# Expert input path: token rows scattered straight into expert order in DRAM and loaded by plain DMA, replacing the token-id scatter and row gathers

A Trainium2 kernel in raw Bass, reviewed for correctness before it was run.

## The reference

~~~python
import numpy as np
import jax
import jax.numpy as jnp
def _softmax(x, axis=-1):
    return jax.nn.softmax(x, axis=axis)
def _gelu(x):
    return jax.nn.gelu(x, approximate=True)
def _silu(x):
    return jax.nn.silu(x)
def _sigmoid(x):
    return jax.nn.sigmoid(x)
def _layernorm(x, axis=-1, eps=1e-05):
    m = jnp.mean(x, axis=axis, keepdims=True)
    v = jnp.var(x, axis=axis, keepdims=True)
    return (x - m) / jnp.sqrt(v + eps)
def _scatter_add(tgt, idx, src, axis=0):
    return tgt.at[idx].add(src)
def _segment_sum(src, seg, n):
    return jax.ops.segment_sum(src, seg, n)
kernel_name = 'mk_recurrent_d1_jaxref_r4_087aae'
def setup_inputs(seed: int=0):
    np.random.seed(seed)
    _w = jnp.asarray
    def _L0_attn_setup():
        import jax, jax.numpy as jnp
        import numpy as np
        import math
        EPS_LN = 1e-05
        SCALE = 16.0
        def layer_norm(x, g):
            mean = jnp.mean(x, axis=-1, keepdims=True)
            var = jnp.var(x, axis=-1, keepdims=True)
            return (x - mean) * jax.lax.rsqrt(var + EPS_LN) * g
        def l2norm(t):
            n = jnp.linalg.norm(t, axis=-1, keepdims=True)
            return t / jnp.maximum(n, 1e-12)
        key = jax.random.key(seed)
        ks = jax.random.split(key, 4)
        b, n, dim, h, dh = (4, 512, 256, 8, 64)
        inner = h * dh
        x = jax.random.normal(ks[0], (b, n, dim), dtype=jnp.float32)
        Wq = jax.random.normal(ks[1], (dim, inner), dtype=jnp.float32) * dim ** (-0.5)
        Wkv = jax.random.normal(ks[2], (dim, 2 * dh), dtype=jnp.float32) * dim ** (-0.5)
        Wout = jax.random.normal(ks[3], (inner, dim), dtype=jnp.float32) * inner ** (-0.5)
        norm_g = jnp.ones((dim,), dtype=jnp.float32)
        out_norm_g = jnp.ones((dim,), dtype=jnp.float32)
        return {'x': x, 'norm_g': norm_g, 'Wq': Wq, 'Wkv': Wkv, 'Wout': Wout, 'out_norm_g': out_norm_g}
    _L0_attn_in = _L0_attn_setup()
    def _L0_ffn_setup():
        import jax, jax.numpy as jnp
        import numpy as np
        TOP_K = 2
        CAP_FACTOR = 1.25
        def _gelu(x):
            return 0.5 * x * (1.0 + jnp.tanh(jnp.sqrt(2.0 / jnp.pi) * (x + 0.044715 * x ** 3)))
        key = jax.random.key(seed)
        ks = jax.random.split(key, 6)
        B, S, D, F, E = (4, 512, 256, 1024, 8)
        return {'hidden_states': jax.random.normal(ks[0], (B, S, D), dtype=jnp.float32), 'wr': jax.random.normal(ks[1], (E, D), dtype=jnp.float32) * 0.02, 'w1': jax.random.normal(ks[2], (E, D, F), dtype=jnp.float32) * 0.02, 'b1': jnp.zeros((E, F), dtype=jnp.float32), 'w2': jax.random.normal(ks[3], (E, F, D), dtype=jnp.float32) * 0.02, 'b2': jnp.zeros((E, D), dtype=jnp.float32)}
    _L0_ffn_in = _L0_ffn_setup()
    _d = {'L0_attn_x': _L0_attn_in['x'], 'L0_attn_norm_g': _L0_attn_in['norm_g'], 'L0_attn_Wq': _L0_attn_in['Wq'], 'L0_attn_Wkv': _L0_attn_in['Wkv'], 'L0_attn_Wout': _L0_attn_in['Wout'], 'L0_attn_out_norm_g': _L0_attn_in['out_norm_g'], 'L0_ffn_wr': _L0_ffn_in['wr'], 'L0_ffn_w1': _L0_ffn_in['w1'], 'L0_ffn_b1': _L0_ffn_in['b1'], 'L0_ffn_w2': _L0_ffn_in['w2'], 'L0_ffn_b2': _L0_ffn_in['b2']}
    _x0 = _d['L0_attn_x']
    _d['L0_attn_x'] = jax.random.normal(jax.random.fold_in(jax.random.key(seed), 1), (4, 2048, 256), dtype=_x0.dtype)
    del _x0
    return _d
def reference(L0_attn_x, L0_attn_norm_g, L0_attn_Wq, L0_attn_Wkv, L0_attn_Wout, L0_attn_out_norm_g, L0_ffn_wr, L0_ffn_w1, L0_ffn_b1, L0_ffn_w2, L0_ffn_b2):
    def _L0_attn_ref(x, norm_g, Wq, Wkv, Wout, out_norm_g):
        import jax, jax.numpy as jnp
        import numpy as np
        import math
        EPS_LN = 1e-05
        SCALE = 16.0
        def layer_norm(x, g):
            mean = jnp.mean(x, axis=-1, keepdims=True)
            var = jnp.var(x, axis=-1, keepdims=True)
            return (x - mean) * jax.lax.rsqrt(var + EPS_LN) * g
        def l2norm(t):
            n = jnp.linalg.norm(t, axis=-1, keepdims=True)
            return t / jnp.maximum(n, 1e-12)
        b, n, dim = x.shape
        h = 8
        dh = Wkv.shape[-1] // 2
        xn = layer_norm(x, norm_g)
        q = xn @ Wq
        kv = xn @ Wkv
        k, v = (kv[..., :dh], kv[..., dh:])
        q = q.reshape(b, n, h, dh).transpose(0, 2, 1, 3)
        q = q * SCALE
        q = l2norm(q)
        k = l2norm(k)
        rs = math.sqrt(SCALE)
        q = q * rs
        k = k * rs
        sim = jnp.einsum('bhid,bjd->bhij', q, k)
        attn = jax.nn.softmax(sim.astype(jnp.float32), axis=-1).astype(sim.dtype)
        out = jnp.einsum('bhij,bjd->bhid', attn, v)
        out = out.transpose(0, 2, 1, 3).reshape(b, n, h * dh)
        out = out @ Wout
        return layer_norm(out, out_norm_g)
    def _L0_ffn_ref(hidden_states, wr, w1, b1, w2, b2):
        import jax, jax.numpy as jnp
        import numpy as np
        TOP_K = 2
        CAP_FACTOR = 1.25
        def _gelu(x):
            return 0.5 * x * (1.0 + jnp.tanh(jnp.sqrt(2.0 / jnp.pi) * (x + 0.044715 * x ** 3)))
        B, S, D = hidden_states.shape
        E = wr.shape[0]
        x = hidden_states.reshape(-1, D)
        T = x.shape[0]
        logits = x @ wr.T
        vals, idx = jax.lax.top_k(logits, TOP_K)
        sparse = jnp.full((T, E), -jnp.inf, dtype=logits.dtype)
        sparse = sparse.at[jnp.arange(T)[:, None], idx].set(vals)
        gating = jax.nn.softmax(sparse, axis=-1)
        cap = max(8, int(max(1, T * TOP_K // E) * CAP_FACTOR))
        mask = (idx[:, :, None] == jnp.arange(E)).any(axis=1)
        pos = jnp.cumsum(mask.astype(jnp.int32), axis=0) - 1
        keep = mask & (pos < cap)
        slot = jnp.where(keep, pos, cap)
        e_grid = jnp.broadcast_to(jnp.arange(E)[None, :], (T, E))
        t_grid = jnp.broadcast_to(jnp.arange(T)[:, None], (T, E))
        dispatch = jnp.full((E, cap + 1), T, dtype=jnp.int32)
        dispatch = dispatch.at[e_grid, slot].set(t_grid)[:, :cap]
        x_pad = jnp.concatenate([x, jnp.zeros((1, D), x.dtype)], axis=0)
        g_pad = jnp.concatenate([gating, jnp.zeros((1, E), gating.dtype)], axis=0)
        xg = x_pad[dispatch]
        h = _gelu(jnp.einsum('ecd,edf->ecf', xg, w1) + b1[:, None, :])
        y = jnp.einsum('ecf,efd->ecd', h, w2) + b2[:, None, :]
        g = g_pad[dispatch, jnp.arange(E)[:, None]]
        wy = y * g[..., None]
        out = jax.ops.segment_sum(wy.reshape(-1, D), dispatch.reshape(-1), num_segments=T + 1)[:T]
        return out.reshape(B, S, D)
    x = L0_attn_x
    xn = _layernorm(x, axis=-1)
    s = _L0_attn_ref(xn, L0_attn_norm_g, L0_attn_Wq, L0_attn_Wkv, L0_attn_Wout, L0_attn_out_norm_g)
    g = _silu(_L0_ffn_ref(xn, L0_ffn_wr, L0_ffn_w1, L0_ffn_b1, L0_ffn_w2, L0_ffn_b2))
    x = x + s * g
    return x
_drawn_inputs = setup_inputs
def setup_inputs(seed=0):
    import zlib
    import numpy as np
    out = dict(_drawn_inputs(seed))
    spreads = {'L0_attn_norm_g': (1.0, 0.583),
     'L0_attn_out_norm_g': (1.0, 0.6),
     'L0_ffn_b1': (0.0, 0.573),
     'L0_ffn_b2': (0.0, 0.1)}
    factors = {}
    for name, (base, spread) in spreads.items():
        noise = np.random.default_rng([zlib.crc32(name.encode()), seed]).standard_normal(out[name].shape)
        drawn = base * np.exp(spread * noise) if base else spread * noise
        out[name] = jnp.asarray(drawn.astype(out[name].dtype))
    for name, factor in factors.items():
        out[name] = (out[name] * factor).astype(out[name].dtype)
    return out
~~~

## The kernel before

This version passed the check below.

Parts that the change does not touch are left out, as marked.

~~~python
from contextlib import ExitStack
import numpy as np
import concourse.bass as bass
from concourse import mybir
F32 = mybir.dt.float32
F16 = mybir.dt.float16
BF16 = mybir.dt.bfloat16
I32 = mybir.dt.int32
ALU = mybir.AluOpType
ACT = mybir.ActivationFunctionType
AX = mybir.AxisListType.X
P = 128
GT = 4
TOP_K = 2
EPS = 1e-5
SCALE = 16.0
MIN_NORM = 1e-12
BANK = 512
NP = 5
LAG = 4
S_TURN = 9
K_TURN = 9
Q_TURN = 11
O_TURN = 4
O_PROJECT = 7
POOL_EVERY = 5
# ... lines 27 to 51 left out
def build_program(nc, x, norm_g, Wq, Wkv, Wout, out_norm_g, wr, w1, b1, w2, b2, out):
    B, S, D = x.shape
    INNER = Wq.shape[1]
    DH = Wkv.shape[1] // 2
    H = INNER // DH
    E, _, F = w1.shape
    T = B * S
    NT = T // P
    GP = GT * P
    NG = NT // GT
    BG = S // GP
    KB = S // P
    DC = D // P
    FC = F // P
    IC = INNER // P
    CAP = max(8, int(max(1, T * TOP_K // E) * 1.25))
    CT = CAP // P
    ROWS = E * CAP
    VW = 2 * DH + 1
    W = 2 * DH
    NPAIR = KB // 2
    STEPS = H * NPAIR
    NSTEP = NG * STEPS
    NQ = CT // GT
    FG = E * NQ
    XG = 2 * BG - 1
    CUT = (XG + 1) * STEPS
    EARLY = (XG + 1) * GT
    assert DH == 64 and D == 256 and GP == BANK and CAP % GP == 0 and NT * E == BANK
    x_rows = x.rearrange("b s d -> (b s) d")
    out_rows = out.rearrange("b s d -> (b s) d")
    x_groups = x_rows.rearrange("(g j p) d -> g p j d", j=GT, p=P)
    x_tiles = x_rows.rearrange("(t p) d -> t p d", p=P)
    out_tiles = out_rows.rearrange("(t p) d -> t p d", p=P)
    xn_rows = nc.dram_tensor("xn_rows", [T, 2 * D], F16).ap()
    slot_token = nc.dram_tensor("slot_token", [ROWS + TOP_K * T, 1], I32).ap()
    expert_rows = nc.dram_tensor("expert_rows", [ROWS, D], F32).ap()
    attn_rows = nc.dram_tensor("attn_rows", [EARLY * P, D], F32).ap()
    xT_rows = nc.dram_tensor("xT_rows", [NG, P, 2 * DC, GP], F16).ap()
    xn_groups = xn_rows.rearrange("(g j p) d -> g p j d", j=GT, p=P)
    expert_tiles = expert_rows.rearrange("(e p j) d -> e p j d", p=P, j=CT)
    attn_tiles = attn_rows.rearrange("(t p) d -> t p d", p=P)
    PRE, POST = S_TURN + 33, 48
    slots = [("pre", i, 0) for i in range(PRE)]
    def attention_slots(first, end):
        for n in range(first, end + LAG):
            slots.append(("att", n if n < end else None, n - LAG if n - LAG >= first else None))
# ... lines 99 to 118 left out
    S_AT = [3 * g for g in range(BG)] + [base[0] + 24 * (g - BG) + 12 for g in range(BG, NG)]
    KV_AT = [S_TURN + 3 + 6 * g for g in range(BG)]
    KV_AT += [base[g - BG] + 38 for g in range(BG, NG)]
    Q_AT = [S_TURN + 3 + 6 * j for j in range(GT)]
    for t in range(GT, NT):
        Q_AT.append(base[t // GT - 1] + 16 * (t % GT))
    O_AT = []
# ... lines 126 to 133 left out
    C_AT = [base[XG + 1] + 20 + 13 * t if t < EARLY else O_AT[t] + 9 for t in range(NT)]
    C_ORDER = sorted(range(NT), key=lambda t: C_AT[t])
    C_SEQ = {t: i for i, t in enumerate(C_ORDER)}
    R_AT = S_AT[-1] + S_TURN + 6
    SCATTER_AT = R_AT + 44
    W_AT = [R_AT + 46, R_AT + 62] + [place["hidden", NQ * (e - 1), 0] + 14 for e in range(2, E)]
# ... lines 140 to 146 left out
    with ExitStack() as ctx:
        def sb(name, shape, dt):
            return ctx.enter_context(nc.sbuf_tensor(name, shape, dt))
        def sem(name):
            return ctx.enter_context(nc.semaphore(name))
        def flat(buf, dt):
            names = " ".join("abcd"[:len(buf.shape) - 1])
            return buf[tuple([slice(None)] * len(buf.shape))].rearrange(f"p {names} -> p ({names})").bitcast(dt)
        def cut(row, i, shape):
            n = int(np.prod(shape))
            piece = row[:, i * n:(i + 1) * n]
            return piece if len(shape) == 1 else piece.rearrange("p (a b) -> p a b", a=shape[0])
        pairs = [ctx.enter_context(nc.psum_tensor(f"pair{i}", [P, 2 * BANK], F32)) for i in range(2)]
        banks = [ctx.enter_context(nc.psum_tensor(f"bank{i}", [P, BANK], F32)) for i in range(4)]
# ... lines 161 to 163 left out
        ident32 = sb("ident32", [P, P], F32)
        ident16 = sb("ident16", [P, P], F16)
        identb = sb("identb", [P, P], BF16)
        upto = sb("upto", [P, P], BF16)
        onesb = sb("onesb", [P, P], BF16)
        minus_half = sb("minus_half", [P, H], F32)
        token_id = sb("token_id", [P, NT], I32)
        g_cols = sb("g_cols", [P, DC], F32)
        wrT = sb("wrT", [P, DC, E], F32)
        wr_parts = sb("wr_parts", [P, DC, 3, E], BF16)
        b1T = sb("b1T", [P, E * FC], F32)
        out_g = sb("out_g", [P, D], F32)
        wq_hi = sb("wq_hi", [P, DC, INNER], BF16)
# ... lines 177 to 182 left out
        rstd = sb("rstd", [P, NG, 2, GT], F32)
        half_rstd = sb("half_rstd", [P, NT], F32)
        logits = sb("logits", [P, NT, E], F32)
        gate = [sb(f"gate{k}", [P, NT], F32) for k in range(TOP_K)]
        scatter_to = [sb(f"scatter_to{k}", [P, NT], I32) for k in range(TOP_K)]
        gather_from = [sb(f"gather_from{k}", [P, NT], I32) for k in range(TOP_K)]
        slot_ids = sb("slot_ids", [P, E, CT], I32)
        s_xin = sb("s_xin", [P, GT, D], F32)
        s_hl = [sb(f"s_hl{i}", [P, GT, 2, D], F16) for i in range(2)]
        bn_s = sb("bn_s", [P, GT, 6], F32)
        var_s = sb("var_s", [P, 3, GT], F32)
        xT_out = sb("xT_out", [P, 2 * DC, GP], F16)
        c_work = [sb(f"c_work{i}", [P, 2 * D], F32) for i in range(2)]
        kv_f = sb("kv_f", [P, GT, W], F32)
        k_n = sb("k_n", [P, GT, DH], F32)
        k_small = sb("k_small", [P, 3, GT], F32)
        khl = sb("khl", [P, GT, 2, 2, DH], F16)
        q_f = sb("q_f", [P, H, DH], F32)
        q_n = sb("q_n", [P, H, DH], F32)
# ... lines 202 to 216 left out
        PAIR = 2 * BANK
# ... lines 218 to 228 left out
        xgT = [cut(flat(kT[1], F16), i, [2 * DC, GP]) for i in range(2)]
        b2_rows = [cut(flat(vhl_row[1], F32), i, [D]) for i in range(2)]
        y_got = [cut(flat(w1_lo[0], F32), i, [TOP_K, D]) for i in range(2)]
        x_again = [cut(flat(w1_lo[1], F32), i, [D]) for i in range(2)]
        res = [cut(flat(w1_lo[1], F32), 2 + i, [D]) for i in range(2)]
        early_x = [cut(flat(att[g // 2], F32), g % 2, [GT, D]) for g in range(BG)]
        start_f32, start_i32 = arena[:, 0:6144].bitcast(F32), arena[:, 6144:8192].bitcast(I32)
        wr_sb, b1_sb = start_f32[0:E, 0:D], start_f32[0:E * FC, D:D + P]
        zero_ids = start_i32[:, 0:ROWS // P]
        att_top = [flat(a, BF16).rearrange("p (j c t) -> p j c t", j=GT, t=2) for a in att]
        def x_of(g):
            return early_x[g] if g < BG else s_xin
        def xT_of(g):
            return xT[:, :, g * GP:(g + 1) * GP] if g < BG else xT_out[:, :, :]
        def work(buf, n):
# ... lines 244 to 251 left out
        m1, m2, best_key, dd, den, _, pk, kk = [vecs[:, i * NT:(i + 1) * NT] for i in range(8)]
        trash = [trash_v[:, k * NT:(k + 1) * NT] for k in range(TOP_K)]
        mask16 = work(w2_hl[1], 4)[3].bitcast(BF16).rearrange("p t e -> p (t e)")[:, 0:NT * E]
        params_loaded, pool_const, dve_const = sem("params_loaded"), sem("pool_const"), sem("dve_const")
        small_turned, small_copied = sem("small_turned"), sem("small_copied")
        raw_loaded = [sem(f"raw_loaded{i}") for i in range(2)]
        wr_split, wr_left = sem("wr_split"), sem("wr_left")
        weights_hi, weights_lo = sem("weights_hi"), sem("weights_lo")
        s_loaded, s_stat, s_aggr, s_var, s_inv, s_var2, s_rstd = [sem(n) for n in (
            "s_loaded", "s_stat", "s_aggr", "s_var", "s_inv", "s_var2", "s_rstd")]
        early_loaded = [sem(f"early_loaded{g}") for g in range(BG)]
        s_normed, s_hi, s_lo, s_turned, s_turned_copied, s_scored, s_logits = [sem(n) for n in (
            "s_normed", "s_hi", "s_lo", "s_turned", "s_turned_copied", "s_scored", "s_logits")]
# ... lines 265 to 276 left out
        o_lo, o_turned, oT_copied, o_projected, o_stat, o_aggr, o_var, o_rstd = [
            sem(n) for n in ("o_lo", "o_turned", "oT_copied", "o_projected", "o_stat", "o_aggr", "o_var", "o_rstd")]
        s_ready = sem("s_ready")
        s_moved = [sem(f"s_moved{i}") for i in range(3)]
        routed, route_iota, route_exp, route_counted = [sem(n) for n in (
            "routed", "route_iota", "route_exp", "route_counted")]
        ids_scattered, ids_zeroed, ids_loaded = sem("ids_scattered"), sem("ids_zeroed"), sem("ids_loaded")
        b2_loaded = [sem(f"b2_loaded{i}") for i in range(2)]
        x_gathered = [sem(f"x_gathered{i}") for i in range(2)]
        xg_turned, xgT_copied, hidden, gelued, h_cast, h_rest = [sem(n) for n in (
            "xg_turned", "xgT_copied", "hidden", "gelued", "h_cast", "h_rest")]
        expert_out, y_done = sem("expert_out"), sem("y_done")
        y_stored = [sem(f"y_stored{i}") for i in range(2)]
# ... lines 290 to 295 left out
        NPIECE = 3 + 4 * E
        PIECE_AT = [1, 2, 7] + [W_AT[e] + 3 * k for e in range(E) for k in range(4)]
# ... lines 298 to 329 left out
        N_ROUTE = {"prefer": 1, "base_row": 2, "trash0": 3, "trash1": 4, "gap": 16, "mask": 18, "total": 22,
# ... lines 331 to 333 left out
        def _(engine):
            pe, clock = Queue(engine), Clock()
            side = Ring(lent + side_banks)
            def small_transposes():
                bank, _ = side.take(small_copied, 2)
                where["small"] = bank
                pe.wait_ge(params_loaded, 64)
                pe.wait_ge(pool_const, 2)
                for c in range(DC):
                    nc.tensor.transpose(bank[:, c * E:(c + 1) * E], wr_sb[:, c * P:(c + 1) * P], ident32[0:E, 0:E])
                nc.tensor.transpose(bank[:, 64:64 + E * FC], b1_sb[:, :],
                                    ident32[0:E * FC, 0:E * FC]).then_inc(small_turned, 1)
                yield
            def statistics(g):
                X = xT_of(g)
                for half in range(2):
                    yield from clock.at(S_AT[g] + S_TURN + half)
                    bank, free = side.take(s_turned_copied, 2 * g + half + 1)
                    where["xT", g, half] = bank
                    if free:
                        pe.wait_ge(*free)
                    pe.wait_ge(s_lo, g + 1)
                    pe.wait_ge(dve_const, 5)
                    view = bank.bitcast(F16)
                    n = 0
                    for k in range(2):
                        for c in range(DC):
                            for j in range(2):
                                t = nc.tensor.transpose(view[:, n * P:(n + 1) * P],
# ... lines 363 to 371 left out
                pe.wait_ge(s_turned_copied, 2 * (g + 1))
                pe.wait_ge(wr_split, 3)
                for j in range(GT):
                    for kind, parts in ((0, 3), (1, 2)):
                        for c in range(DC):
                            at = j * 3 * E
                            t = nc.tensor.matmul(bank[:, at:at + parts * E], X[:, kind * DC + c, j * P:(j + 1) * P],
                                                 wr_parts[:, c, 0:parts, :].rearrange("p k e -> p (k e)"),
                                                 start=(j == 0 and kind == 0 and c == 0),
                                                 stop=(kind == 1 and c == DC - 1), skip_group_check=True)
                t.then_inc(s_scored, 1)
            def route():
                yield from clock.at(R_AT + 20)
                bank, free = side.take(routed, N_ROUTE["counted"])
                where["route"] = bank
                if free:
                    pe.wait_ge(*free)
                pe.wait_ge(dve_const, 5)
                pe.wait_ge(routed, N_ROUTE["mask"])
                nc.tensor.matmul(bank[:, :], onesb[:, :], mask16, start=True, stop=True).then_inc(route_counted, 1)
                pe.wait_ge(routed, N_ROUTE["total"])
                nc.tensor.matmul(bank[:, :], upto[:, :], mask16, start=True, stop=True).then_inc(route_counted, 1)
            def await_xT(g):
                if g < BG:
# ... lines 396 to 486 left out
            def scores(n):
# ... lines 488 to 491 left out
                if n == CUT:
                    pe.wait_ge(gelued, FG * FC)
                pe.wait_ge(exped, n - 1)
                for i in range(2):
                    kb = 2 * pr + i
# ... lines 497 to 501 left out
            def weigh(n):
                g, h, pr, hh = step(n)
                b, s, bank = g // BG, n % NP, acc_banks[hh % 2]
                V = vhl[b % 2]
                pe.wait_ge(exped, n + 1)
                pe.wait_ge(v_split, BG * b + 2 * pr // GT + 1)
                if n == CUT:
                    pe.wait_ge(y_done, FG * GT)
                if pr == 0:
                    pe.wait_ge(divided, hh - 1)
# ... lines 512 to 525 left out
                        cols = slice(i * BANK + qb * P, i * BANK + (qb + 1) * P)
                        t = nc.tensor.matmul(bank[:, at:at + DH + 1], p_lo[:, s, cols], V[:, kb, 0:DH + 1],
                                             start=False, stop=(kb == KB - 1), skip_group_check=True)
                t.then_inc(weighed, 1)
            def turn_gathered(fg):
                i = fg % 2
                pe.wait_ge(x_gathered[i], 16 * GT * (fg // 2 + 1))
                for half in range(2):
                    bank, free = side.take(xgT_copied, 2 * fg + half + 1)
                    where["xgT", fg, half] = bank
                    pe.wait_ge(*free)
                    view = bank.bitcast(F16)
                    n = 0
                    for k in range(2 * DC):
                        for j in range(2):
                            t = nc.tensor.transpose(view[:, n * P:(n + 1) * P],
                                                    xg[i][:, 2 * half + j, k * P:(k + 1) * P], ident16[:, :])
                            n += 1
                    t.then_inc(xg_turned, 1)
            def first_layer(fg, f):
                e, k = fg // NQ, fg * FC + f
                bank = lent[k % 4]
                pe.wait_ge(exped, CUT)
                pe.wait_ge(gelued, k - 3)
                pe.wait_ge(xgT_copied, 2 * (fg + 1))
# ... lines 551 to 553 left out
                for c in range(DC):
                    for w, kind in ((w1_hi, c), (w1_hi, DC + c), (w1_lo, c)):
                        t = nc.tensor.matmul(bank, w[e % 2][:, c, cols], xgT[fg % 2][:, kind, :],
                                             start=(n == 0), stop=(n == 3 * DC - 1))
                        n += 1
                t.then_inc(hidden, 1)
            def second_layer(fg, j):
                e, k = fg // NQ, fg * GT + j
                bank = acc_banks[j % 2]
                pe.wait_ge(h_rest, FC * (fg + 1))
                pe.wait_ge(divided, CUT // NPAIR)
                pe.wait_ge(y_done, k - 1)
# ... lines 566 to 595 left out
        def _(engine):
# ... lines 597 to 638 left out
            def prepare_kv(g):
# ... lines 640 to 651 left out
                if b == 3:
                    act.wait_ge(hidden, FG * FC)
                cast(kT[b % 2][:, :, gi * GP:(gi + 1) * GP], where["kT", g].bitcast(F16).rearrange(
                    "p (k c) -> p k c", k=2)).then_inc(kT_copied, 1)
            def prepare_q(t_id):
# ... lines 657 to 674 left out
                cast(qT[g % 2][:, :, j * P:(j + 1) * P], where["qT", t_id].bitcast(F16).rearrange(
                    "p (h c) -> p h c", h=H)).then_inc(qT_copied, 1)
            def project_out(t_id):
                yield from clock.at(O_AT[t_id] + O_TURN)
                act.wait_ge(o_turned, t_id + 1)
                act.wait_ge(o_projected, t_id)
                cast(oT[:, :, :], where["oT", t_id].bitcast(BF16).rearrange(
                    "p (k c) -> p k c", k=2 * IC)).then_inc(oT_copied, 1)
            def combine(t_id):
                i = C_SEQ[t_id]
                f, w = c_work[i % 2][:, 0:D], c_work[i % 2][:, D:2 * D]
                yield from clock.at(C_AT[t_id] + 8)
                act.wait_ge(y_gathered[i % 2], 16 * TOP_K * (i // 2 + 1))
                act.wait_ge(routed, N_ROUTE["all"])
                act.wait_ge(c_added, i - 1)
                nc.scalar.activation(f, y_got[i % 2][:, 0, :], ACT.Copy,
                                     scale=gate[0][:, t_id:t_id + 1]).then_inc(f_first, 1)
                yield from clock.at(C_AT[t_id] + 10)
                act.wait_ge(f_both, i + 1)
                nc.scalar.activation(w, f, ACT.Tanh, scale=0.5).then_inc(c_tanh, 1)
            def exponent(n):
                act.wait_ge(scored, n + 1)
                if n == 0:
                    act.wait_ge(small_turned, 1)
                    act.wait_ge(ids_zeroed, 16)
                if n == CUT:
                    act.wait_ge(expert_out, FG * GT)
                act.wait_ge(weighed, n - NP + 1)
                nc.scalar.activation(p_f32[:, n % NP, :], pairs[n % 2][:, :], ACT.Exp).then_inc(exped, 1)
            def copy_turned(fg):
                act.wait_ge(scored, CUT)
                act.wait_ge(hidden, FC * (fg - 1))
                for half in range(2):
                    act.wait_ge(xg_turned, 2 * fg + half + 1)
                    cast(xgT[fg % 2][:, :, half * 2 * P:(half + 1) * 2 * P],
                         where["xgT", fg, half].bitcast(F16).rearrange("p (k c) -> p k c", k=2 * DC)
                         ).then_inc(xgT_copied, 1)
            def gelu(fg, f):
                e, k = fg // NQ, fg * FC + f
                act.wait_ge(hidden, k + 1)
                act.wait_ge(h_rest, k - 1)
                act.wait_ge(small_copied, 2)
                nc.scalar.activation(h_f32[k % 2], lent[k % 4], ACT.Gelu_apprx_tanh,
                                     bias=b1T[:, e * FC + f:e * FC + f + 1]).then_inc(gelued, 1)
                act.wait_ge(gelued, k + 1)
                act.wait_ge(weighed, CUT)
                act.wait_ge(expert_out, GT * (fg - 1))
                cast(h_hi[fg % 2][:, f, :], h_f32[k % 2]).then_inc(h_cast, 1)
            def main(kind, a, b):
                if kind == "att":
# ... lines 725 to 733 left out
                combine(t) for t in C_ORDER])
        @block.vector
        def _(engine):
            dve, clock = Queue(engine), Clock()
            def constants():
                nc.vector.memset(minus_half[:, :], -0.5).then_inc(dve_const, 1)
                nc.vector.memset(zero_ids[:, :], 0).then_inc(dve_const, 1)
                nc.vector.memset(onesb[:, :], 1.0).then_inc(dve_const, 1)
                dve.wait_ge(pool_const, 2)
                nc.vector.tensor_copy(ident16[:, :], ident32[:, :]).then_inc(dve_const, 1)
                nc.vector.tensor_copy(identb[:, :], ident32[:, :]).then_inc(dve_const, 1)
                yield from clock.at(1)
                dve.wait_ge(small_copied, 1)
                nc.vector.tensor_copy(wr_parts[:, :, 0, :], wrT[:, :, :]).then_inc(wr_split, 1)
                for k in range(2):
                    dve.wait_ge(wr_split, k + 1)
                    nc.vector.tensor_tensor(wrT[:, :, :], wrT[:, :, :], wr_parts[:, :, k, :],
                                            ALU.subtract).then_inc(wr_left, 1)
                    dve.wait_ge(wr_left, k + 1)
                    nc.vector.tensor_copy(wr_parts[:, :, k + 1, :], wrT[:, :, :]).then_inc(wr_split, 1)
            def weights(p):
                yield from clock.at(PIECE_AT[p] + 2)
# ... lines 756 to 913 left out
            def prepare_kv(g):
# ... lines 915 to 917 left out
                V = vhl[b % 2][:, gi * GT:(gi + 1) * GT, :]
# ... lines 919 to 1006 left out
            def divide(hh):
# ... lines 1008 to 1013 left out
                if h == 0:
# ... lines 1015 to 1018 left out
                    if g == XG + 2:
                        for i in range(2):
                            dve.wait_ge(y_stored[i], 16 * FG // 2)
                nc.vector.tensor_tensor(att[g % 2][:, :, h, :], acc[:, :, 0:DH],
                                        oden[:, :, :].to_broadcast([P, GT, DH]), ALU.mult).then_inc(divided, 1)
            def low(n):
                dve.wait_ge(exped, n + 1)
                dve.wait_ge(weighed, n - NP + 1)
                nc.vector.tensor_tensor(p_lo[:, n % NP, :], p_f32[:, n % NP, :], p_top[:, n % NP, :, 1],
# ... lines 1028 to 1033 left out
            def sum_rows(fg, j):
# ... lines 1035 to 1037 left out
                dve.wait_ge(b2_loaded[e % 2], 16 * (e // 2 + 1))
                dve.wait_ge(o_turned, EARLY)
                dve.wait_ge(y_stored[fg % 2], 16 * (fg // 2))
                nc.vector.tensor_tensor(yout[fg % 2][:, j, :], acc_banks[j % 2][:, 0:D], b2_rows[e % 2],
# ... lines 1042 to 1055 left out
        def _(engine):
            pool, clock = Queue(engine), Clock()
            def constants():
                nc.gpsimd.memset(ident32[:, :], 0.0).then_inc(pool_const, 1)
                pool.wait_ge(pool_const, 1)
                nc.gpsimd.affine_select(out=ident32[:, :], in_=ident32[:, :], compare_op=ALU.not_equal, fill=1.0,
                                        base=0, pattern=[[-1, P]], channel_multiplier=1).then_inc(pool_const, 1)
                nc.gpsimd.memset(upto[:, :], 1.0).then_inc(pool_const, 1)
                pool.wait_ge(pool_const, 3)
                nc.gpsimd.affine_select(out=upto[:, :], in_=upto[:, :], compare_op=ALU.is_ge, fill=0.0, base=0,
                                        pattern=[[1, P]], channel_multiplier=-1).then_inc(pool_const, 1)
                nc.gpsimd.iota(token_id[:, :], [[P, NT]], base=0, channel_multiplier=1).then_inc(pool_const, 1)
                yield
            def power(o, i, n):
                return nc.gpsimd.tensor_tensor(o, i, minus_half[:, 0:n], ALU.pow)
            def statistics(g):
                yield from clock.at(S_AT[g])
                pool.wait_ge(dve_const, 1)
                pool.wait_ge(s_var2, g + 1)
                power(rstd[:, g, :, :].rearrange("p k j -> p (k j)"),
                      var_s[:, 0:2, :].rearrange("p k j -> p (k j)"), 2 * GT).then_inc(s_rstd, 1)
            def route():
                yield from clock.at(R_AT)
                nc.gpsimd.iota(iota_i, [[0, NT], [-1, E]], base=E, channel_multiplier=0).then_inc(route_iota, 1)
                pool.wait_ge(routed, N_ROUTE["prefer"])
                nc.gpsimd.iota(iota_i, [[0, NT], [CAP, E]], base=0, channel_multiplier=0).then_inc(route_iota, 1)
                ii = iota_i.rearrange("p t e -> p (t e)")[:, 0:NT]
                yield
                for k in range(TOP_K):
                    pool.wait_ge(routed, N_ROUTE["trash0"] if k else N_ROUTE["base_row"])
                    nc.gpsimd.iota(ii, [[P, NT]], base=ROWS + k * T, channel_multiplier=1).then_inc(route_iota, 1)
                for t in range(NT):
                    yield from clock.at(SCATTER_AT + 2 * t)
                    pool.wait_ge(routed, N_ROUTE["all"])
                    pool.wait_ge(ids_zeroed, 16)
                    for k in range(TOP_K):
                        nc.gpsimd.indirect_dma_start(
                            slot_token, bass.IndirectOffsetOnAxis(scatter_to[k][:, t:t + 1], 0),
                            token_id[:, t:t + 1], None).then_inc(ids_scattered, 16)
            def prepare_kv(g):
                yield from clock.at(KV_AT[g] + 2)
                pool.wait_ge(k_var, g + 1)
                power(k_small[:, 2, :], k_small[:, 1, :], GT).then_inc(k_rstd, 1)
            def prepare_q(t_id):
                yield from clock.at(Q_AT[t_id] + 2)
                pool.wait_ge(q_var, t_id + 1)
                power(q_small[:, 2, :], q_small[:, 1, :], H).then_inc(q_rstd, 1)
            def project_out(t_id):
                yield from clock.at(O_AT[t_id] + O_PROJECT + 1)
                pool.wait_ge(o_var, t_id + 1)
                power(half_rstd[:, t_id:t_id + 1], o_small[:, 10:11], 1).then_inc(o_rstd, 1)
            def combine(t_id):
                i = C_SEQ[t_id]
                yield from clock.at(C_AT[t_id])
                pool.wait_ge(f_both, i - 1)
                pool.wait_ge(expert_out, FG * GT)
                pool.wait_ge(routed, N_ROUTE["all"])
                for k in range(2):
                    pool.wait_ge(y_stored[k], 16 * FG // 2)
                for k in range(TOP_K):
                    nc.gpsimd.indirect_dma_start(
                        y_got[i % 2][:, k, :], None, expert_rows,
                        bass.IndirectOffsetOnAxis(gather_from[k][:, t_id:t_id + 1], 0)).then_inc(y_gathered[i % 2], 16)
                yield from clock.at(C_AT[t_id] + 14)
                pool.wait_ge(c_times, i + 1)
                pool.wait_ge(x_again_loaded[i % 2], 16 * (i // 2 + 1))
                pool.wait_ge(out_stored[i % 2], 16 * (i // 2))
                nc.gpsimd.tensor_tensor(res[i % 2], c_work[i % 2][:, D:2 * D], x_again[i % 2],
                                        ALU.add).then_inc(c_added, 1)
            def gather(fg):
                i = fg % 2
                yield from clock.at(experts_at if fg < 2 else place["hidden", fg - 2, FC - 1])
                pool.wait_ge(ids_loaded, 16)
                for k in range(2):
                    pool.wait_ge(s_stored[k], 16 * NG // 2)
                pool.wait_ge(o_turned, XG * GT)
                pool.wait_ge(xg_turned, 2 * (fg - 1))
                e, q = divmod(fg, NQ)
                for j in range(GT):
                    nc.gpsimd.indirect_dma_start(
                        xg[i][:, j, :], None, xn_rows,
                        bass.IndirectOffsetOnAxis(slot_ids[:, e, q * GT + j:q * GT + j + 1], 0)
                    ).then_inc(x_gathered[i], 16)
            def low(n):
                pool.wait_ge(exped, n + 1)
                pool.wait_ge(weighed, n - NP + 1)
                nc.gpsimd.tensor_tensor(p_lo[:, n % NP, :], p_f32[:, n % NP, :], p_top[:, n % NP, :, 1],
                                        ALU.subtract).then_inc(lowed_pool, 1)
            def main(kind, a, b):
                if kind == "att" and a is not None and on_pool(a):
                    low(a)
            clock.run(slots, main, [constants()] + [statistics(g) for g in reversed(range(NG))] + [route()] + [
                prepare_kv(g) for g in range(NG)] + [prepare_q(t) for t in range(NT)] + [
                project_out(t) for t in range(NT)] + [combine(t) for t in C_ORDER] + [gather(fg) for fg in range(FG)])
        @block.sync
        def _(engine):
            sp, clock = Queue(engine), Clock()
            def parameters():
                nc.sync.dma_start(g_cols[:, :], norm_g.rearrange("(c p) -> p c", p=P),
                                  allow_slow_non_contiguous=True).then_inc(params_loaded, 16)
                nc.sync.dma_start(wr_sb[:, :], wr).then_inc(params_loaded, 16)
                nc.sync.dma_start(b1_sb[:, :], b1.rearrange("e (f p) -> (e f) p", p=P)).then_inc(params_loaded, 16)
                nc.sync.dma_start(out_g[:, :], out_norm_g.partition_broadcast(P)).then_inc(params_loaded, 16)
                yield from clock.at(8)
                sp.wait_ge(dve_const, 2)
                nc.sync.dma_start(slot_token[0:ROWS, :].rearrange("(p j) o -> p (j o)", p=P),
                                  zero_ids[:, :]).then_inc(ids_zeroed, 16)
            def weights(p):
                yield from clock.at(PIECE_AT[p] - 3)
                if p >= 2:
                    sp.wait_ge(weights_lo, parts_to[p - 2])
                src = piece_source(p)
                nc.sync.dma_start(raw[p % 2][:, 0:piece_width(p)].rearrange("p (a b) -> p a b", b=src.shape[2]),
                                  src).then_inc(raw_loaded[p % 2], 16)
            def bias(e):
                yield from clock.at(max(W_AT[e], place["weigh", CUT - 1] + 1))
                sp.wait_ge(weighed, CUT)
                sp.wait_ge(y_done, GT * NQ * (e - 1))
                nc.sync.dma_start(b2_rows[e % 2], b2[e].partition_broadcast(P)).then_inc(b2_loaded[e % 2], 16)
            def statistics(g):
                if g < BG:
                    nc.sync.dma_start(x_of(g), x_groups[g]).then_inc(early_loaded[g], 16)
                else:
                    yield from clock.at(S_AT[g] - 4)
                    if g > BG:
                        sp.wait_ge(s_lo, g)
                    nc.sync.dma_start(x_of(g)[:, :, :], x_groups[g]).then_inc(s_loaded, 16)
                yield from clock.at(S_AT[g] + S_TURN)
                sp.wait_ge(s_lo, g + 1)
                nc.sync.dma_start(xn_groups[g], s_hl[g % 2][:, :, :, :].rearrange("p j k d -> p j (k d)")
                                  ).then_inc(s_stored[g % 2], 16)
                if g >= BG:
                    yield from clock.at(S_AT[g] + S_TURN + 2)
                    sp.wait_ge(s_turned_copied, 2 * (g + 1))
                    nc.sync.dma_start(xT_rows[g], xT_out[:, :, :]).then_inc(xT_stored, 16)
            def prepare_kv(g):
                if g < BG:
                    return
                gi = g % BG
                yield from clock.at(KV_AT[g] - 3)
                sp.wait_ge(xT_stored, 16 * (g - BG + 1))
                sp.wait_ge(q_projected, GT * (g - BG + 1))
                sp.wait_ge(kv_projected, g)
                sp.wait_ge(s_scored, g - BG + 1)
                nc.sync.dma_start(xT[:, :, gi * GP:(gi + 1) * GP], xT_rows[g]).then_inc(xT_loaded, 16)
            def load_ids():
                yield from clock.at(SCATTER_AT + 2 * NT)
                sp.wait_ge(ids_scattered, 16 * NT * TOP_K)
                nc.sync.dma_start(slot_ids[:, :, :], slot_token[0:ROWS, :].rearrange(
                    "(e p j) o -> p e (j o)", p=P, j=CT)).then_inc(ids_loaded, 16)
            def project_out(t_id):
                yield from clock.at(O_AT[t_id] + 9)
                if t_id < EARLY:
                    sp.wait_ge(s_ready, t_id + 1)
                    nc.sync.dma_start(attn_tiles[t_id], s_rows[t_id % 3][:, :]).then_inc(s_moved[t_id % 3], 16)
            def store_rows(fg):
                e, q = divmod(fg, NQ)
                yield from clock.at(place["second", fg, GT - 1] + 1)
                sp.wait_ge(y_done, GT * (fg + 1))
                nc.sync.dma_start(expert_tiles[e, :, q * GT:(q + 1) * GT, :], yout[fg % 2]
                                  ).then_inc(y_stored[fg % 2], 16)
            def combine(t_id):
                i = C_SEQ[t_id]
                yield from clock.at(C_AT[t_id])
                sp.wait_ge(expert_out, FG * GT)
                if t_id < EARLY:
                    sp.wait_ge(s_moved[t_id % 3], 16 * (t_id // 3 + 1))
                    if t_id >= 2:
                        sp.wait_ge(c_times, C_SEQ[t_id - 2] + 1)
                    nc.sync.dma_start(c_rows[t_id % 2], attn_tiles[t_id]).then_inc(c_loaded[t_id % 2], 16)
                sp.wait_ge(c_added, i - 1)
                nc.sync.dma_start(x_again[i % 2], x_tiles[t_id]).then_inc(x_again_loaded[i % 2], 16)
                yield from clock.at(C_AT[t_id] + 15)
                sp.wait_ge(c_added, i + 1)
                nc.sync.dma_start(out_tiles[t_id], res[i % 2]).then_inc(out_stored[i % 2], 16)
            def main(kind, a, b):
                pass
            clock.run(slots, main, [statistics(g) for g in range(NG)] + [parameters()] + [
                weights(p) for p in range(NPIECE)] + [bias(e) for e in range(E)] + [prepare_kv(g) for g in range(NG)] + [
                load_ids()] + [project_out(t) for t in range(NT)] + [store_rows(fg) for fg in range(FG)] + [
                combine(t) for t in C_ORDER])
            for i in range(2):
                sp.wait_ge(out_stored[i], 16 * NT // 2)
_INS = ["L0_attn_x", "L0_attn_norm_g", "L0_attn_Wq", "L0_attn_Wkv", "L0_attn_Wout", "L0_attn_out_norm_g",
        "L0_ffn_wr", "L0_ffn_w1", "L0_ffn_b1", "L0_ffn_w2", "L0_ffn_b2"]
def kernel(**inputs):
# ... lines 1242 to 1245 left out
    for name in _INS:
        a = np.ascontiguousarray(inputs[name])
        arrays[f"in_{name}"] = a
        args.append(nc.dram_tensor(f"in_{name}", a.shape, mybir.dt.from_np(a.dtype), kind="ExternalInput").ap())
    shape = arrays["in_L0_attn_x"].shape
    args.append(nc.dram_tensor("out_0", shape, F32, kind="ExternalOutput").ap())
# ... lines 1252 to 1255 left out
~~~

## The change

The earlier version scattered token ids into a slot table, read the table back, and gathered normalised rows per expert with 160 indirect DMAs on the Pool queue. This version zeroes an expert-ordered DRAM buffer `routed_rows` during early attention. It then stages each token tile through the idle `xT_out` buffer and scatters the full fp16 hi/lo rows to their expert slots. Each expert group's input becomes one plain load on the sync queue, and the scatters are paced against the attention steps.

~~~diff
--- before.py
+++ after.py
@@ -83,13 +83,17 @@
     x_groups = x_rows.rearrange("(g j p) d -> g p j d", j=GT, p=P)
     x_tiles = x_rows.rearrange("(t p) d -> t p d", p=P)
     out_tiles = out_rows.rearrange("(t p) d -> t p d", p=P)
     xn_rows = nc.dram_tensor("xn_rows", [T, 2 * D], F16).ap()
-    slot_token = nc.dram_tensor("slot_token", [ROWS + TOP_K * T, 1], I32).ap()
+    routed_rows = nc.dram_tensor("routed_rows", [ROWS + TOP_K * T, 2 * D], F16).ap()
     expert_rows = nc.dram_tensor("expert_rows", [ROWS, D], F32).ap()
     attn_rows = nc.dram_tensor("attn_rows", [EARLY * P, D], F32).ap()
     xT_rows = nc.dram_tensor("xT_rows", [NG, P, 2 * DC, GP], F16).ap()
     xn_groups = xn_rows.rearrange("(g j p) d -> g p j d", j=GT, p=P)
+    NZERO = ROWS // (2 * P)
+    zeroed_rows = routed_rows[0:ROWS, :].rearrange("(i p j) d -> i p (j d)", p=P, j=2)
+    xn_tiles = xn_rows.rearrange("(t p) d -> t p d", p=P)
+    routed_tiles = routed_rows[0:ROWS, :].rearrange("(e p j) d -> e p j d", p=P, j=CT)
     expert_tiles = expert_rows.rearrange("(e p j) d -> e p j d", p=P, j=CT)
     attn_tiles = attn_rows.rearrange("(t p) d -> t p d", p=P)
     PRE, POST = S_TURN + 33, 48
     slots = [("pre", i, 0) for i in range(PRE)]
@@ -166,9 +170,8 @@
         identb = sb("identb", [P, P], BF16)
         upto = sb("upto", [P, P], BF16)
         onesb = sb("onesb", [P, P], BF16)
         minus_half = sb("minus_half", [P, H], F32)
-        token_id = sb("token_id", [P, NT], I32)
         g_cols = sb("g_cols", [P, DC], F32)
         wrT = sb("wrT", [P, DC, E], F32)
         wr_parts = sb("wr_parts", [P, DC, 3, E], BF16)
         b1T = sb("b1T", [P, E * FC], F32)
@@ -185,14 +188,14 @@
         logits = sb("logits", [P, NT, E], F32)
         gate = [sb(f"gate{k}", [P, NT], F32) for k in range(TOP_K)]
         scatter_to = [sb(f"scatter_to{k}", [P, NT], I32) for k in range(TOP_K)]
         gather_from = [sb(f"gather_from{k}", [P, NT], I32) for k in range(TOP_K)]
-        slot_ids = sb("slot_ids", [P, E, CT], I32)
         s_xin = sb("s_xin", [P, GT, D], F32)
         s_hl = [sb(f"s_hl{i}", [P, GT, 2, D], F16) for i in range(2)]
         bn_s = sb("bn_s", [P, GT, 6], F32)
         var_s = sb("var_s", [P, 3, GT], F32)
         xT_out = sb("xT_out", [P, 2 * DC, GP], F16)
+        moving = [cut(flat(xT_out, F16), i, [2 * D]) for i in range(4)]
         c_work = [sb(f"c_work{i}", [P, 2 * D], F32) for i in range(2)]
         kv_f = sb("kv_f", [P, GT, W], F32)
         k_n = sb("k_n", [P, GT, DH], F32)
         k_small = sb("k_small", [P, 3, GT], F32)
@@ -231,11 +234,10 @@
         y_got = [cut(flat(w1_lo[0], F32), i, [TOP_K, D]) for i in range(2)]
         x_again = [cut(flat(w1_lo[1], F32), i, [D]) for i in range(2)]
         res = [cut(flat(w1_lo[1], F32), 2 + i, [D]) for i in range(2)]
         early_x = [cut(flat(att[g // 2], F32), g % 2, [GT, D]) for g in range(BG)]
-        start_f32, start_i32 = arena[:, 0:6144].bitcast(F32), arena[:, 6144:8192].bitcast(I32)
+        start_f32 = arena[:, 0:6144].bitcast(F32)
         wr_sb, b1_sb = start_f32[0:E, 0:D], start_f32[0:E * FC, D:D + P]
-        zero_ids = start_i32[:, 0:ROWS // P]
         att_top = [flat(a, BF16).rearrange("p (j c t) -> p j c t", j=GT, t=2) for a in att]
         def x_of(g):
             return early_x[g] if g < BG else s_xin
         def xT_of(g):
@@ -254,9 +256,9 @@
         mask16 = work(w2_hl[1], 4)[3].bitcast(BF16).rearrange("p t e -> p (t e)")[:, 0:NT * E]
         params_loaded, pool_const, dve_const = sem("params_loaded"), sem("pool_const"), sem("dve_const")
         small_turned, small_copied = sem("small_turned"), sem("small_copied")
         raw_loaded = [sem(f"raw_loaded{i}") for i in range(2)]
-        wr_split, wr_left = sem("wr_split"), sem("wr_left")
+        wr_split, wr_left, zero_made = sem("wr_split"), sem("wr_left"), sem("zero_made")
         weights_hi, weights_lo = sem("weights_hi"), sem("weights_lo")
         s_loaded, s_stat, s_aggr, s_var, s_inv, s_var2, s_rstd = [sem(n) for n in (
             "s_loaded", "s_stat", "s_aggr", "s_var", "s_inv", "s_var2", "s_rstd")]
         early_loaded = [sem(f"early_loaded{g}") for g in range(BG)]
@@ -279,9 +281,10 @@
         s_ready = sem("s_ready")
         s_moved = [sem(f"s_moved{i}") for i in range(3)]
         routed, route_iota, route_exp, route_counted = [sem(n) for n in (
             "routed", "route_iota", "route_exp", "route_counted")]
-        ids_scattered, ids_zeroed, ids_loaded = sem("ids_scattered"), sem("ids_zeroed"), sem("ids_loaded")
+        rows_zeroed = sem("rows_zeroed")
+        rows_loaded, rows_scattered = [[sem(f"{n}{i}") for i in range(4)] for n in ("rows_loaded", "rows_scattered")]
         b2_loaded = [sem(f"b2_loaded{i}") for i in range(2)]
         x_gathered = [sem(f"x_gathered{i}") for i in range(2)]
         xg_turned, xgT_copied, hidden, gelued, h_cast, h_rest = [sem(n) for n in (
             "xg_turned", "xgT_copied", "hidden", "gelued", "h_cast", "h_rest")]
@@ -352,9 +355,9 @@
                     where["xT", g, half] = bank
                     if free:
                         pe.wait_ge(*free)
                     pe.wait_ge(s_lo, g + 1)
-                    pe.wait_ge(dve_const, 5)
+                    pe.wait_ge(dve_const, 4)
                     view = bank.bitcast(F16)
                     n = 0
                     for k in range(2):
                         for c in range(DC):
@@ -385,9 +388,9 @@
                 bank, free = side.take(routed, N_ROUTE["counted"])
                 where["route"] = bank
                 if free:
                     pe.wait_ge(*free)
-                pe.wait_ge(dve_const, 5)
+                pe.wait_ge(dve_const, 4)
                 pe.wait_ge(routed, N_ROUTE["mask"])
                 nc.tensor.matmul(bank[:, :], onesb[:, :], mask16, start=True, stop=True).then_inc(route_counted, 1)
                 pe.wait_ge(routed, N_ROUTE["total"])
                 nc.tensor.matmul(bank[:, :], upto[:, :], mask16, start=True, stop=True).then_inc(route_counted, 1)
@@ -528,9 +531,9 @@
                                              start=False, stop=(kb == KB - 1), skip_group_check=True)
                 t.then_inc(weighed, 1)
             def turn_gathered(fg):
                 i = fg % 2
-                pe.wait_ge(x_gathered[i], 16 * GT * (fg // 2 + 1))
+                pe.wait_ge(x_gathered[i], 16 * (fg // 2 + 1))
                 for half in range(2):
                     bank, free = side.take(xgT_copied, 2 * fg + half + 1)
                     where["xgT", fg, half] = bank
                     pe.wait_ge(*free)
@@ -695,9 +698,8 @@
             def exponent(n):
                 act.wait_ge(scored, n + 1)
                 if n == 0:
                     act.wait_ge(small_turned, 1)
-                    act.wait_ge(ids_zeroed, 16)
                 if n == CUT:
                     act.wait_ge(expert_out, FG * GT)
                 act.wait_ge(weighed, n - NP + 1)
                 nc.scalar.activation(p_f32[:, n % NP, :], pairs[n % 2][:, :], ACT.Exp).then_inc(exped, 1)
@@ -736,9 +738,9 @@
         def _(engine):
             dve, clock = Queue(engine), Clock()
             def constants():
                 nc.vector.memset(minus_half[:, :], -0.5).then_inc(dve_const, 1)
-                nc.vector.memset(zero_ids[:, :], 0).then_inc(dve_const, 1)
+                nc.vector.memset(h_f32[0], 0.0).then_inc(zero_made, 1)
                 nc.vector.memset(onesb[:, :], 1.0).then_inc(dve_const, 1)
                 dve.wait_ge(pool_const, 2)
                 nc.vector.tensor_copy(ident16[:, :], ident32[:, :]).then_inc(dve_const, 1)
                 nc.vector.tensor_copy(identb[:, :], ident32[:, :]).then_inc(dve_const, 1)
@@ -1063,9 +1065,8 @@
                 nc.gpsimd.memset(upto[:, :], 1.0).then_inc(pool_const, 1)
                 pool.wait_ge(pool_const, 3)
                 nc.gpsimd.affine_select(out=upto[:, :], in_=upto[:, :], compare_op=ALU.is_ge, fill=0.0, base=0,
                                         pattern=[[1, P]], channel_multiplier=-1).then_inc(pool_const, 1)
-                nc.gpsimd.iota(token_id[:, :], [[P, NT]], base=0, channel_multiplier=1).then_inc(pool_const, 1)
                 yield
             def power(o, i, n):
                 return nc.gpsimd.tensor_tensor(o, i, minus_half[:, 0:n], ALU.pow)
             def statistics(g):
@@ -1084,15 +1085,18 @@
                 for k in range(TOP_K):
                     pool.wait_ge(routed, N_ROUTE["trash0"] if k else N_ROUTE["base_row"])
                     nc.gpsimd.iota(ii, [[P, NT]], base=ROWS + k * T, channel_multiplier=1).then_inc(route_iota, 1)
                 for t in range(NT):
-                    yield from clock.at(SCATTER_AT + 2 * t)
-                    pool.wait_ge(routed, N_ROUTE["all"])
-                    pool.wait_ge(ids_zeroed, 16)
                     for k in range(TOP_K):
+                        at = SCATTER_AT + 2 * t + k
+                        yield from clock.at(at)
+                        pool.wait_ge(routed, N_ROUTE["all"])
+                        pool.wait_ge(rows_zeroed, 16 * NZERO)
+                        pool.wait_ge(rows_loaded[t % 4], 16 * (t // 4 + 1))
+                        pool.wait_ge(exped, slots[at][1] - 1)
                         nc.gpsimd.indirect_dma_start(
-                            slot_token, bass.IndirectOffsetOnAxis(scatter_to[k][:, t:t + 1], 0),
-                            token_id[:, t:t + 1], None).then_inc(ids_scattered, 16)
+                            routed_rows, bass.IndirectOffsetOnAxis(scatter_to[k][:, t:t + 1], 0),
+                            moving[t % 4], None).then_inc(rows_scattered[t % 4], 16)
             def prepare_kv(g):
                 yield from clock.at(KV_AT[g] + 2)
                 pool.wait_ge(k_var, g + 1)
                 power(k_small[:, 2, :], k_small[:, 1, :], GT).then_inc(k_rstd, 1)
@@ -1121,22 +1125,8 @@
                 pool.wait_ge(x_again_loaded[i % 2], 16 * (i // 2 + 1))
                 pool.wait_ge(out_stored[i % 2], 16 * (i // 2))
                 nc.gpsimd.tensor_tensor(res[i % 2], c_work[i % 2][:, D:2 * D], x_again[i % 2],
                                         ALU.add).then_inc(c_added, 1)
-            def gather(fg):
-                i = fg % 2
-                yield from clock.at(experts_at if fg < 2 else place["hidden", fg - 2, FC - 1])
-                pool.wait_ge(ids_loaded, 16)
-                for k in range(2):
-                    pool.wait_ge(s_stored[k], 16 * NG // 2)
-                pool.wait_ge(o_turned, XG * GT)
-                pool.wait_ge(xg_turned, 2 * (fg - 1))
-                e, q = divmod(fg, NQ)
-                for j in range(GT):
-                    nc.gpsimd.indirect_dma_start(
-                        xg[i][:, j, :], None, xn_rows,
-                        bass.IndirectOffsetOnAxis(slot_ids[:, e, q * GT + j:q * GT + j + 1], 0)
-                    ).then_inc(x_gathered[i], 16)
             def low(n):
                 pool.wait_ge(exped, n + 1)
                 pool.wait_ge(weighed, n - NP + 1)
                 nc.gpsimd.tensor_tensor(p_lo[:, n % NP, :], p_f32[:, n % NP, :], p_top[:, n % NP, :, 1],
@@ -1145,9 +1135,9 @@
                 if kind == "att" and a is not None and on_pool(a):
                     low(a)
             clock.run(slots, main, [constants()] + [statistics(g) for g in reversed(range(NG))] + [route()] + [
                 prepare_kv(g) for g in range(NG)] + [prepare_q(t) for t in range(NT)] + [
-                project_out(t) for t in range(NT)] + [combine(t) for t in C_ORDER] + [gather(fg) for fg in range(FG)])
+                project_out(t) for t in range(NT)] + [combine(t) for t in C_ORDER])
         @block.sync
         def _(engine):
             sp, clock = Queue(engine), Clock()
             def parameters():
@@ -1156,11 +1146,8 @@
                 nc.sync.dma_start(wr_sb[:, :], wr).then_inc(params_loaded, 16)
                 nc.sync.dma_start(b1_sb[:, :], b1.rearrange("e (f p) -> (e f) p", p=P)).then_inc(params_loaded, 16)
                 nc.sync.dma_start(out_g[:, :], out_norm_g.partition_broadcast(P)).then_inc(params_loaded, 16)
                 yield from clock.at(8)
-                sp.wait_ge(dve_const, 2)
-                nc.sync.dma_start(slot_token[0:ROWS, :].rearrange("(p j) o -> p (j o)", p=P),
-                                  zero_ids[:, :]).then_inc(ids_zeroed, 16)
             def weights(p):
                 yield from clock.at(PIECE_AT[p] - 3)
                 if p >= 2:
                     sp.wait_ge(weights_lo, parts_to[p - 2])
@@ -1197,13 +1184,29 @@
                 sp.wait_ge(q_projected, GT * (g - BG + 1))
                 sp.wait_ge(kv_projected, g)
                 sp.wait_ge(s_scored, g - BG + 1)
                 nc.sync.dma_start(xT[:, :, gi * GP:(gi + 1) * GP], xT_rows[g]).then_inc(xT_loaded, 16)
-            def load_ids():
-                yield from clock.at(SCATTER_AT + 2 * NT)
-                sp.wait_ge(ids_scattered, 16 * NT * TOP_K)
-                nc.sync.dma_start(slot_ids[:, :, :], slot_token[0:ROWS, :].rearrange(
-                    "(e p j) o -> p e (j o)", p=P, j=CT)).then_inc(ids_loaded, 16)
+            def zero_rows(i):
+                yield from clock.at(base[0] + 3 * i)
+                sp.wait_ge(zero_made, 1)
+                nc.sync.dma_start(zeroed_rows[i], h_f32[0].bitcast(F16)).then_inc(rows_zeroed, 16)
+            def move_rows(t):
+                i = t % 4
+                yield from clock.at(SCATTER_AT + 2 * t - 6)
+                sp.wait_ge(xT_stored, 16 * (NG - BG))
+                for k in range(2):
+                    sp.wait_ge(s_stored[k], 16 * NG // 2)
+                sp.wait_ge(s_scored, NG)
+                sp.wait_ge(rows_scattered[i], 16 * TOP_K * (t // 4))
+                nc.sync.dma_start(moving[i], xn_tiles[t]).then_inc(rows_loaded[i], 16)
+            def load_routed(fg):
+                e, q = divmod(fg, NQ)
+                yield from clock.at(experts_at if fg < 2 else place["hidden", fg - 2, FC - 1])
+                for i in range(4):
+                    sp.wait_ge(rows_scattered[i], 16 * TOP_K * NT // 4)
+                sp.wait_ge(o_turned, XG * GT)
+                sp.wait_ge(xg_turned, 2 * (fg - 1))
+                nc.sync.dma_start(xg[fg % 2], routed_tiles[e, :, q * GT:(q + 1) * GT, :]).then_inc(x_gathered[fg % 2], 16)
             def project_out(t_id):
                 yield from clock.at(O_AT[t_id] + 9)
                 if t_id < EARLY:
                     sp.wait_ge(s_ready, t_id + 1)
@@ -1231,9 +1234,9 @@
             def main(kind, a, b):
                 pass
             clock.run(slots, main, [statistics(g) for g in range(NG)] + [parameters()] + [
                 weights(p) for p in range(NPIECE)] + [bias(e) for e in range(E)] + [prepare_kv(g) for g in range(NG)] + [
-                load_ids()] + [project_out(t) for t in range(NT)] + [store_rows(fg) for fg in range(FG)] + [
+                zero_rows(i) for i in range(NZERO)] + [move_rows(t) for t in range(NT)] + [load_routed(fg) for fg in range(FG)] + [project_out(t) for t in range(NT)] + [store_rows(fg) for fg in range(FG)] + [
                 combine(t) for t in C_ORDER])
             for i in range(2):
                 sp.wait_ge(out_stored[i], 16 * NT // 2)
 _INS = ["L0_attn_x", "L0_attn_norm_g", "L0_attn_Wq", "L0_attn_Wkv", "L0_attn_Wout", "L0_attn_out_norm_g",
~~~

## The check

The check is the build for the chip, then a run in the instruction-level simulator with its race detector on. The run must end, and the outputs must be finite and agree with the reference within bounds. The ways it can end:

A. it passes
B. a data race: two accesses to the same memory (SBUF, PSUM or DRAM) that nothing orders, a PSUM bank conflict among them
C. a semaphore race: a wait that different increments can meet, or an increment or clear that is not ordered with a wait and can change what the wait sees
D. deadlock or hang: instructions wait on each other for ever, whether the build finds the cycle, the simulator stops, or the run times out
E. NaN or inf turns up in an output or on the way
F. wrong values: finite, but they differ from the reference by more than the check allows
G. a read of memory that was never written or still holds another tile's data, or an access out of bounds
H. the build refuses the kernel: no space, an operand or instruction that the hardware rules do not allow, or a check of the builder such as low-precision accumulation
I. the chip stops the program with an error

## The review, before the run

Sizes: T=8192, NT=64, NG=16, BG=4, CAP=2560, CT=20, ROWS=20480, NQ=5, FG=40, CUT=512, NZERO=80.

**Zero source, `h_f32[0]`.** DVE writes it once (`zero_made`), and SP waits on that. The 80 DMAs read it from slot `base[0]` to `base[0]+237`. The next visible writer is `gelu(0,0)`. It is ordered by `rows_zeroed` 1280, then scatter, `rows_scattered`, `x_gathered`, the transposes, `hidden`, and ACT.

The storage behind `h_f32` is defined in lines not shown. `gelu` writes it before ACT's `weighed, CUT` wait, so it is apparently not in the probability arena. `c_work` has exactly its size and is visibly used only after `expert_out`. If it shared bytes with a statistics, q/k or routing scratch buffer, the zero reads would race. This place deserves the least trust.

**Dropped `ids_zeroed` wait in `exponent(0)`.** It protected `zero_ids` in the arena, which is gone. `wr_sb` and `b1_sb` remain guarded by `small_turned`. Safe if `h_f32` is outside the arena.

**Staging, `moving` over `xT_out`.** Four pieces of 512 fp16 fill [P,4,512] exactly. Earlier users are the xT stores (12×16=192, waited) and the scoring matmuls (`s_scored, NG`, waited). The copies into it precede both. The last store is issued at `base[0]+287`; `move_rows(0)` runs at `base[0]+329`. `xn_rows` is complete, since each `s_stored[k]` reaches 128.

**Ring counts.** For tile t, the pool waits `rows_loaded[t%4]` at 16(t//4+1), one load per turn. SP waits `rows_scattered[t%4]` at 32(t//4), which is every earlier increment, so both scatters have finished reading. `load_routed` waits 16·2·16=512 on each of the four semaphores, the exact totals. No partial count of overlapping DMAs can satisfy a wait.

**DRAM.** The scatters follow all zeroing (`16 * NZERO`), and loads follow all scatters. Valid slots and trash rows (`ROWS + k*T + token`) are distinct, and unordered scatters into one table also occurred in the passing version. Unfilled slots now hold zeros rather than token 0, so they stay finite. All rows below ROWS are written.

**Layout.** `(e p j)` matches the old `slot_ids` view and `expert_tiles`. The load shape [128,4,512] fp16 matches `xg`. A zero block is [128,1024] fp16, which is 512 fp32 reinterpreted.

**`xg` reuse.** `xg_turned ≥ 2(fg-1)` covers group fg-2. `o_turned, XG*GT` is kept. `x_gathered` is now 16 per group, and the PE wait changed to match.

**Constants.** `dve_const` now totals 4, and both visible waits of 5 became 4. `ident16` and `identb` are increments 3 and 4. `pool_const` drops to 4, and the visible waits need at most 3. A stale 5 in omitted code would hang.

**Deadlock.** Scatter slots run from `SCATTER_AT`=`base[0]+335` to `base[0]+462`. They lie below CUT, so `slots[at][1]` should be an integer step. The pool at step n needs only exponents through n-2. SP at `SCATTER_AT+2t-6` needs the pool at `SCATTER_AT+2t-7`. Edges point back in slot time, and most SP producers visibly lead their consumers by several slots.

SP can now stall on `routed` from `SCATTER_AT+2`. Routing is scheduled to end near `SCATTER_AT`, and the raw piece DVE needs next is issued at `SCATTER_AT-1`.

`load_routed(0)` stalls SP on `o_turned` 28 at the slot where the pool used to stall. The pool also carried `low` and `o_rstd`, so that slot must already lie at or after nearly all of the producers.

**Build.** No SBUF is added and two small buffers go. Semaphores rise by seven. The indirect scatter is issued from gpsimd, plain copies from sync, with no casts. Removed names do not reappear in visible code.

**Numerics.** The fp16 hi/lo bytes reaching the experts are unchanged for every used slot.

Chances: A 0.66, B 0.14, C 0.03, D 0.07, E 0.01, F 0.03, G 0.02, H 0.03, I 0.01.

Forecast: A

## The result

The version passed the check. It also gave the right result on a Trainium2 chip.

## Why

The version passed in the simulator and gave the right result on the chip. The risky places hold as follows. What a slip would have done is reasoned from the code; none of those variants was run.

**Staging ring over `xT_out`.** The four `moving` pieces reuse the buffer that held the transposed tokens. Its last readers are the scoring matmuls and the xT stores. `move_rows` waits for both with `sp.wait_ge(s_scored, NG)` and `sp.wait_ge(xT_stored, 16 * (NG - BG))`, that is 16 and 192. With these waits, a row load cannot overwrite bytes that those readers are still reading.

Reuse of a piece is guarded by `sp.wait_ge(rows_scattered[i], 16 * TOP_K * (t // 4))`. Each turn has two scatters of 16, so the second turn waits for 32, the third for 64. A wait for `16 * (t // 4)` could have passed while a scatter still read the piece. There is one semaphore per piece, and each wait asks for every increment issued so far, so no mixture of partial completions can satisfy it.

**Order in DRAM.** Three stages write or read `routed_rows`.

- The 80 zeroing DMAs finish before any scatter: `pool.wait_ge(rows_zeroed, 16 * NZERO)`, which is 1280.
- All 128 scatters finish before any load: each of four semaphores must reach `16 * TOP_K * NT // 4`, which is 512, the exact total.
- The source `xn_rows` is complete before it is read, because `move_rows` now carries the wait `sp.wait_ge(s_stored[k], 16 * NG // 2)`, whose counterpart the deleted `gather` held on the Pool queue.

The first wait keeps a late zero block from erasing a scattered row. Dropping the zeroing itself would have left unfilled slots unwritten, which the simulator holds as NaN.

**Changed counts.** Two semaphores changed both their totals and their waits. A third, `pool_const`, drops from 5 to 4, and its visible waits ask for at most 3. `dve_const` now ends at 4, because the memset of the zero source increments `zero_made` instead; a wait of 5 could never be met.

`x_gathered` gets 16 per group in place of 64. In the code, the PE's `turn_gathered(fg)` waits on it and SP's `load_routed(fg)` increments it. Had the PE kept `16 * GT * (fg // 2 + 1)`, `turn_gathered(0)` would need 64 and group 0 supplies 16. The next increment of that semaphore is in `load_routed(2)`, which waits for `xg_turned` at 2, a count that `turn_gathered(0)` has to raise, since later groups queue behind it on the PE. That is a closed cycle.

**Zero source.** `h_f32[0]` is borrowed long before the experts. Its first write by `gelu` lies behind the chain of zeroing, scatter, load, transpose and matmul. It therefore cannot overtake the zero DMAs.

**Layout.** `routed_tiles` uses `(e p j)`, as `expert_tiles` does, so the row that enters at a slot leaves at the same slot. A load with `(e j p)` would have sent results to the wrong tokens with finite values. Changing the order inside a zero block is harmless, since every element is zero.

**What is not settled.** The definition of `h_f32` and the body of `Clock` are among the lines left out. The pass shows that no unordered access to that storage was reported and that the SP queue did not lock up, but not by which lines. No timing is shown, so the gain, and the need for the pacing wait `pool.wait_ge(exped, slots[at][1] - 1)`, remain open.

## On a chip

Here the chip also gave the right result; its repeatability under other DMA timings and other routings stays open. The ordering should carry over: the Trainium skill's page "DMA: Bandwidth & Descriptors" says that only the full completion count means all data has landed, and the code waits for full counts between zeroing, scatter and load. That page also asks for unique destination indices within one scatter; distinct slots and trash rows appear to meet this, though the lines that compute `scatter_to` are left out.

## The review in hindsight

The forecast of A was right. The deciding steps were the counts: "The scatters follow all zeroing (`16 * NZERO`), and loads follow all scatters", together with the ring count of 32 per turn on `rows_scattered`. They close two of the new hazards, reuse of the staging pieces and the order of three kinds of writer and reader in DRAM. The check that `x_gathered` and the PE wait changed together closed one possible hang.

The review put its least trust in the storage behind `h_f32`, and could support that only from its uses, since the definition is left out; the run reported no race there. Its deadlock argument, "Edges point back in slot time", rests on slot numbers and on visible producers rather than on a full walk through the SP queue. It was a fair estimate, and the run that ended agrees with it.

## What to carry to other kernels

When an indirect gather is replaced by a scatter into an ordered DRAM buffer, check three barriers with numbers: initialisation before scatter, scatter before load, and release of each staging piece before its next load. When the number of DMAs per group changes, recompute every wait on that semaphore, and look for a later increment that itself depends on the waiter. When a buffer is borrowed in an idle phase, list its last readers and writers before and its first readers and writers after, and find the wait that separates each. Give each in-flight buffer its own DMA semaphore and wait for the full count.
